# A change to a kernel

A Trainium2 kernel in raw Bass. Each change is traced through the code before it is run; then its result is given, and at the end why.

## The inputs

The reference program's inputs, by name, type and shape:

~~~text
L0_attn_a_hidden_states: float32 [8, 256, 256]
L0_attn_a_wq: float32 [256, 256]
L0_attn_a_wk: float32 [256, 256]
L0_attn_a_wv: float32 [256, 256]
L0_attn_a_wo: float32 [256, 256]
L0_attn_a_bern_u: float32 [1, 16]
L0_attn_b_wq: float32 [256, 3072]
L0_attn_b_wkv_a: float32 [256, 128]
L0_attn_b_wkv_b: float32 [64, 4096]
L0_attn_b_wo: float32 [2048, 256]
L0_attn_b_kv_norm_scale: float32 [64]
L0_ffn_W_gate: float32 [16, 256]
L0_ffn_W_qkv: float32 [768, 256]
~~~

## The kernel

This version passes the check below. Parts that the changes do not touch are left out, as marked.

~~~python
import itertools
from contextlib import ExitStack
import concourse.bass as bass
from concourse import mybir
B, T, D, H = 8, 256, 256, 16
P = 128
NT = T // P
NC = D // P
HD = D // H
NOPE, ROPE, VD, LORA = 128, 64, 128, 64
QH = NOPE + ROPE
SB, RB = T // 10, T // 2
E_TOK = T - RB
KA = SB + RB
KA_PAD = RB + 32
# ... lines 16 to 25 stand in the diff
BIG = 1.0e4
EPS_LN, EPS_RMS = 1e-5, 1e-6
SCALE_B = QH ** -0.5
C_ID, C_MASK = 0, P
C_COS, C_SIN, C_COSK, C_SINK = 2 * P, 2 * P + T, 2 * P + 2 * T, 2 * P + 2 * T + KA_PAD
C_HM = C_SINK + KA_PAD
# ... lines 32 to 37 left out
TX = T + KA_PAD - RB
A_COLS = 5 * D
W_KVA = NOPE
W_ABS = LORA + ROPE
W_PE = W_ABS + H * LORA
# ... lines 43 to 46 left out
GUARD_STEPS = {2: (0, 0), 3: (0, 1), 6: (0, 2), 8: (0, 3), 11: (0, G), 12: (1, 0), 14: (1, 1), 15: (1, 2)}
QT_SLOTS = {10: (0, 1), 11: (2,), 12: (3, 4), 13: (5,), 14: (6,), 15: (7,)}
def hybrid_layers_kernel(nc, x_in, a_wT, a_woT, a_u, f_wT, b_wqn, b_wqp, b_wkT, b_wvT, b_wo, b_wkva,
# ... lines 50 to 56 left out
    with ctx:
        def sb(name, shape, dt=f32, stack=ctx):
            return stack.enter_context(nc.sbuf_tensor(name, shape, dt))
        def sem(name):
            return ctx.enter_context(nc.semaphore(name))
# ... lines 62 to 64 left out
        ident_bf = sb("ident_bf", [P, P], bf16)
        mask_bf = sb("mask_bf", [P, P], bf16)
# ... lines 67 to 79 left out
        q_hi = sb("q_hi", [P, NC, T], f32r)
        q_lo = sb("q_lo", [P, NC, T], f32r)
        q_stack = [sb(f"q_stack{i}", [STK_F, H, T], f32r) for i in range(2)]
        kf_stack = [sb(f"kf_stack{i}", [STK_F, T], f32r) for i in range(3)]
        v_sh = [sb(f"v_sh{i}", [P, NT, VC]) for i in range(3)]
        neg_max = sb("neg_max", [P, 4, NT])
        sums = sb("sums", [P, 4, NT])
        inv_sum = sb("inv_sum", [P, 4, NT])
        weights = sb("weights", [P, 12 * 3 * P])
# ... lines 89 to 95 stand in the diff
        arena = sb("arena", [P, ARENA])
        ident = cst[:, C_ID:C_ID + P]
        probs = weights[:, 0:4 * 3 * P].rearrange("p (h k) -> p h k", h=4)
        probsT = weights[:, 4 * 3 * P:].rearrange("p (h q) -> p h q", h=8)
        ps = [ctx.enter_context(nc.psum_tensor(f"bank{i}", [P, 512], f32)) for i in range(8)]
        ps_s, ps_t, ps_o, ps_a, ps_b = ps[0:3], ps[3:5], ps[5], ps[6], ps[7]
        p1, p2, ps_r = ps[0:2], ps[2:4], ps[4]
        scr_q = [nc.dram_tensor(f"scr_q{i}", [D, T], f32, kind="Internal").ap() for i in range(2)]
        scr_k = [nc.dram_tensor(f"scr_k{i}", [D, KA_PAD], f32, kind="Internal").ap() for i in range(2)]
        s_const = sem("constants_loaded")
# ... lines 106 to 112 stand in the diff
        s_low, s_expo = sem("a_weights_low"), sem("exponent_filled")
# ... lines 114 to 129 stand in the diff
                     qr_dve=4, qr_out=4, qT_ps=8, qT_act=4, qT_dve=4, normed=2 * H, wo_ps=H // 2, scores=H, maxed=H,
                     exp=H, pT_ps=H, copied=H, oT=H // 2, o_ps=H // 2)
        def at(s, name, b, n):
            per = s["per"][name]
            return s[name], b * per + ((s["past"] + 1) * per + n)
# ... lines 135 to 150 left out
        ka_stack = [sb(f"ka_stack{i}", [STK_F, H, KA_PAD], f32r, scope_a) for i in range(2)]
        k_hi = sb("k_hi", [P, NC, KA_PAD], f32r, scope_a)
        k_lo = sb("k_lo", [P, NC, KA_PAD], f32r, scope_a)
# ... lines 154 to 167 left out
        def cut(*shapes):
            lo, views = 0, []
# ... lines 170 to 194 left out
        sa.update(nm=nm, nm_row=nm_row)
# ... lines 196 to 213 left out
        def dve_stats(s, b):
# ... lines 215 to 217 left out
            else:
                v.wait_ge(*at({"f": sa, "b": sf[0], "g": sm}["g" if s is sf[1] else s["kind"]], "x_done", b, 1))
# ... lines 220 to 230 left out
        def dve_normalize(s, b):
            v = nc.vector
            v.wait_ge(*at(s, "rstd", b, 2))
            if s is not sa and b == 0:
                v.wait_ge(*at(sa if s is sf[0] else sf[0] if s is sm else sm, "xT", B - 1, 1))
# ... lines 236 to 241 left out
        def pe_transpose_x(s, b):
            nc.tensor.wait_ge(*at(s, "xn", b, 1))
            for c in range(NC):
                for t in range(NT):
                    last = nc.tensor.transpose(halves(ps_a)[:, c, t * P:(t + 1) * P], xn[:, t, c * P:(c + 1) * P],
                                               ident)
# ... lines 248 to 255 left out
        def act_shift_hi(s, b, o):
            act = nc.scalar
            act.wait_ge(*at(s, "nm_ps", b, o + 1))
            act.wait_ge(*at(s, f"shift{o}", b, 0))
            act.activation(s["nm_row"][0:2 * OCT, 0, o, :].bitcast(f32r), nm_bank(s, b, o), ACT.Copy)\
                .then_inc(s["nm_hi"], 1)
        def dve_shift_lo(s, b, o):
            v = nc.vector
            v.wait_ge(*at(s, "nm_hi", b, o + 1))
            nm_row = s["nm_row"]
            v.tensor_tensor(nm_row[0:2 * OCT, 1, o, :].bitcast(f32r), nm_bank(s, b, o), nm_row[0:2 * OCT, 0, o, :],
                            ALU.subtract).then_inc(s["nm_lo"], 1)
        def sp_put_shift(s, b, o):
# ... lines 269 to 282 stand in the diff
                             part[:, :, :].bitcast(f32)).then_inc(s["q_put"], 16)
        def sp_get_q(s, b, o):
            sp = nc.sync
            sp.wait_ge(*at(s, "q_put", b, 32))
            if s is sf[0] and b < 2:
                sp.wait_ge(*at(sa, "sT_ps", B - 2 + b, (o + 1) * OCT))
# ... lines 289 to 297 stand in the diff
            act.wait_ge(*at(s, "r_ps", b, o))
            act.activation(oT[:, :, :].rearrange("p i q -> p (i q)"), ps_o[:, :], ACT.Copy).then_inc(s["oT"], 1)
        def pe_turn_out(s, b, o):
            for i in range(4):
                last = nc.tensor.transpose(ps_r[:, i * P:(i + 1) * P], oT[:, i // 2, i % 2 * P:(i % 2 + 1) * P], ident)
            last.then_inc(s["r_ps"], 1)
        def dve_quotients(s, b, o):
# ... lines 305 to 308 left out
            v.reciprocal(recip[:, :, :, :].rearrange("p g t j -> p (g t j)"),
                         ps_r[:, :].rearrange("p (n c) -> p n c", c=VC)[:, :, HD]).then_inc(s["y"], 1)
            v.wait_ge(*at(s, "y", b, 3 * o + 1))
            for g in range(2):
                lo = (o * OCT + g * G) * HD
                v.tensor_tensor(y[:, :, lo:lo + G * HD].rearrange("p t (j d) -> p t j d", j=G),
                                halves(ps_r)[:, g, :].rearrange("p (t j c) -> p t j c", t=NT, j=G)[:, :, :, 0:HD],
                                recip[:, g, :, :].unsqueeze(3).to_broadcast([P, NT, G, HD]), ALU.mult).then_inc(s["y"], 1)
# ... lines 317 to 337 left out
        def there(b):
            return 0 <= b < B
        def bank_heads(k):
            oct_, quad, part = k // 6, k % 6 // 3, k % 3
            h = oct_ * OCT + quad * 4
            return (h, 4, 0) if part == 0 else (h + 2 * (part - 1), 2, 1)
        def item_heads(stack, k):
            o, i = divmod(k, 6)
            heads = stack[:, o * OCT:(o + 1) * OCT, :]
            if i < 4:
                return heads.rearrange("p (g j) q -> p g j q", g=2)[:, :, i, :]
            return heads.rearrange("p (g i j) q -> p j g i q", g=2, i=2)[:, :, :, i - 4, P:T]
# ... lines 350 to 355 left out
        def _(sp):
# ... lines 357 to 359 left out
            sp.dma_start(cst[:, 0:C_COS], consts[:, 0:C_COS]).then_inc(s_id, 16)
            sp.dma_start(st_a[:, :, 2 * D:4 * D], a_cols[:, :, 2 * D:4 * D]).then_inc(s_wk, 16)
            sp.dma_start(cst[:, C_COS:C_END], consts[:, C_COS:C_END]).then_inc(s_const, 16)
            sp.dma_start(st_a[:, :, 0:2 * D], a_cols[:, :, 0:2 * D]).then_inc(s_wq, 16)
            sp.dma_start(st_a[:, :, 4 * D:5 * D], a_cols[:, :, 4 * D:5 * D]).then_inc(s_wq, 16)
            sp.dma_start(cst16[:, 0:D + P], consts16).then_inc(s_const, 16)
            sp.dma_start(cst16[:, D + P:D + P + 1], a_u).then_inc(s_const, 16)
            for b in range(1, B):
                sp.dma_start(x_all[:, b * NT * D:(b + 1) * NT * D].rearrange("p (t d) -> p t d", t=NT),
                             x_in[b].rearrange("(t p) d -> p t d", p=P)).then_inc(s_x, 16)
            sp.dma_start(wo_a[:, :, :], a_woT.rearrange("(c p) n -> p c n", p=P)).then_inc(s_w, 16)
            sp.dma_start(st_f, f_cols).then_inc(s_wf, 16)
            sp.dma_start(norm_bc[:, :], b_norm.partition_broadcast(P)).then_inc(s_w, 16)
            begin(sp, sm)
            def put_k(b):
                for o in range(2):
                    sp.wait_ge(*at(sa, f"k_got{o}", b, 0))
                for part, scratch, name in ((k_hi, scr_k[0], "k_hi"), (k_lo, scr_k[1], "k_lo")):
                    sp.wait_ge(*at(sa, name, b, 1))
                    sp.dma_start(scratch.rearrange("(c p) t -> p c t", p=P),
                                 part[:, :, :].bitcast(f32)).then_inc(sa["k_put"], 16)
            def get_k(b, o):
# ... lines 382 to 394 stand in the diff
                if k == 3 and there(b - 1):
                    sp_put_shift(sa, b - 1, 1)
                if k == 6 and there(b + 1):
# ... lines 398 to 406 left out
            def ffn(s, last_layer):
                def store(b):
                    sp.wait_ge(*at(s, "x_done", b, 1))
                    sp.dma_start(out[ds(b, 1)].rearrange("o (t p) d -> p (o t) d", p=P),
# ... lines 411 to 425 left out
            def pieces():
# ... lines 427 to 431 left out
                for c in range(NC):
                    for lo in range(0, H * ROPE, 512):
                        yield (st_pe[:, c, W_ABS + lo:W_ABS + lo + 512],
                               b_wqp.rearrange("(c p) n -> p c n", p=P)[:, c, lo:lo + 512])
# ... lines 436 to 439 left out
            step_f, step_g, piece = ffn(sf[0], False), ffn(sf[1], True), pieces()
            for s, b, k in steps_af():
                (step_a if s is sa else step_f)(b, k)
                if s is not sa and 3 <= b < B - 1 and k % 2 == 1:
                    if (b, k) == (3, 1):
                        sp.wait_ge(*at(sa, "x_done", B - 1, 1))
                    for into, source in itertools.islice(piece, 1 + (b == 3 and k == 1)):
                        sp.dma_start(into, source).then_inc(s_stage, 16)
            for b, k in steps_f():
                step_g(b, k)
            sp.wait_ge(s_out, 16 * B)
        @blk.gpsimd
        def _(pool):
# ... lines 453 to 458 stand in the diff
            y_flat = y[:, :, :].rearrange("p t d -> p (t d)")
            zero = g.to_reg(0.0)
            def rotated(b, n):
                r1, r2, f = (rot1, rot2, q_f) if n == "q" else (krot1, krot2, k_f)
# ... lines 463 to 465 left out
                pool.wait_ge(*at(sa, "q_last" if n == "q" else "e_ps", b, 0))
                g.tensor_tensor(f, r1, r2, ALU.add).then_inc(sa[n + "_f"], 1)
            def low(b, n):
                f, hi, lo = (q_f, q_hi, q_lo) if n == "q" else (k_f, k_hi, k_lo)
                pool.wait_ge(*at(sa, n + "_hi", b, 1))
                pool.wait_ge(*at(sa, n + "_put", b, 0))
                g.tensor_tensor(lo[:, :, :], f, hi[:, :, :].bitcast(f32), ALU.subtract).then_inc(sa[n + "_lo"], 1)
# ... lines 473 to 475 left out
            def clamp(b, o):
                pool.wait_ge(*at(sa, "maxed", b, (o + 1) * OCT))
                g.tensor_scalar(nm[:, o, :], nm[:, o, :], CLAMP, -CLAMP, ALU.min, ALU.max).then_inc(sa["clamped"], 1)
            def guard(b, o, j):
                pool.wait_ge(*at(sa, "exp", b, o * OCT + (2 * j + 1 if j < G else OCT)))
                p = pT[o * G + j] if j < G else psT[:, o, :]
                g.tensor_scalar(p, p, 0.0, None, ALU.max).then_inc(sa["guard"], 1)
            def step_a(b, k):
# ... lines 484 to 501 left out
                if k < 2 and there(b - 2):
                    guard(b - 2, 1, G - 1 + k)
                if k in GUARD_STEPS and there(b - 1):
                    guard(b - 1, *GUARD_STEPS[k])
            def ffn(s):
                def keys_of_f(b):
                    kv_sh = s["gate_room"][-1]
                    pool.wait_ge(*at(s, "k_sel", b, 3))
                    pool.wait_ge(*at(s, "kT_ps", b, 0))
                    g.tensor_copy(k48[:, :, 0:HD], kv_sh).then_inc(s["k48"], 1)
                    pool.wait_ge(*at(s, "k48", b, 1))
# ... lines 513 to 518 stand in the diff
                    pool.wait_ge(*at(s, "exp", b, k + 1))
                    g.affine_select(part, part, [[0, n], [1, P]], ALU.is_ge, zero, base=0, channel_multiplier=-1)\
                        .then_inc(s["causal"], 1)
                def step(b, k):
# ... lines 523 to 570 left out
        def _(act):
# ... lines 572 to 575 left out
            def exp_a(b, k):
                o, j = k // OCT, k % OCT // 2
                act.wait_ge(*at(sa, "sT_ps", b, k + 1))
                wait_since(act, sa, "o_ps", b - 1, o + 1)
                if k % 2 == 0:
                    a.activation(pT[o * G + j], p2[0][:, :], ACT.Exp, scale=-1.0).then_inc(sa["exp"], 1)
                else:
                    a.activation(psT[j * VC:(j + 1) * VC, o, :], p2[1][0:VC, :], ACT.Exp, scale=-1.0)\
                        .then_inc(sa["exp"], 1)
# ... lines 585 to 590 left out
            def step_a(b, k):
                if (b, k) == (-2, 14):
                    act.wait_ge(s_wq, 32)
                    for lo, hi in ((0, 2 * D), (4 * D, 5 * D)):
                        a.activation(a_hi[:, :, lo:hi], st_a[:, :, lo:hi], ACT.Copy).then_inc(s_split, 1)
# ... lines 596 to 600 left out
                if k == 2 and there(b + 1):
                    act.wait_ge(*at(sa, "v_ps", b + 1, 0))
# ... lines 603 to 609 left out
                if k == 9 and there(b + 1):
                    act.wait_ge(*at(sa, "v_ps", b + 1, 1))
# ... lines 612 to 622 left out
                if k == 11 and there(b + 1):
                    act.wait_ge(*at(sa, "tok_ps", b + 1, 1))
                    act.wait_ge(*at(sa, "e_dve", b + 1, 0))
                    a.activation(e_tok[0:H, :], ps_b[0:H, T:2 * T], ACT.Copy).then_inc(sa["e_tok"], 1)
                if k == 13 and there(b + 2):
                    act.wait_ge(*at(sa, "hT", b + 2, 3))
                    act.wait_ge(*at(sa, "x_lo", b + 2, 0))
                    act.wait_ge(*at(sa, "tok_ps", b + 2, 0))
# ... lines 631 to 633 left out
                if k == 15 and there(b + 1):
                    act.wait_ge(*at(sa, "e_dve", b + 1, 1))
                    for i, (lo, hi) in enumerate(((0, 1), (1, RB), (RB, KA))):
                        a.activation(e_row[0:H, lo:hi], e_row[0:H, lo:hi], ACT.Exp, scale=-1.0,
# ... lines 638 to 640 left out
            def ffn(s):
                def exp(b, k):
                    act.wait_ge(*at(s, "sT_ps", b, k + 1))
                    if b == 0:
                        act.wait_ge(*(at(sa, "o_ps", B - 1, 1 + (k >= G)) if s is sf[0] else at(sm, "o_ps", B - 1, H // 2)))
                    wait_since(act, s, "o_ps", b - 1, k // 6 + 1)
# ... lines 647 to 653 stand in the diff
                        act.wait_ge(*at(s, "q_put", b + 1, 0))
                        a.activation(q_hi[:, :, :], halves(ps_b), ACT.Copy).then_inc(s["q_hi"], 1)
                    if k == 3 and there(b - 1):
                        act_shift_hi(s, b - 1, 1)
# ... lines 658 to 665 left out
                        act_out_T(s, b - 1, 0)
                    if k == 11 and there(b + 2):
                        act_x_hi(s, b + 2)
# ... lines 669 to 675 stand in the diff
                return step
            def weights_b(k):
                if k in (1, 2):
                    if k == 1:
                        act.wait_ge(s_stage, 16 * N_STAGED)
                    lo, hi, to = ((0, W_ABS, 0), (W_ABS, W_ABS + H * ROPE, W_PE))[k - 1]
                    a.activation(wb_hi[:, :, to:to + hi - lo], st_pe[:, :, lo:hi], ACT.Copy).then_inc(b_hi, 1)
                if k in range(5, 9):
                    i = k - 5
                    act.wait_ge(b_prep, k)
                    a.activation(wb_hi[:, i // 2, W_ABS + (i % 2) * 512:W_ABS + (i % 2 + 1) * 512],
                                 (ps_a, ps_b)[i % 2][:, :], ACT.Copy).then_inc(b_hi, 1)
# ... lines 688 to 691 left out
            def step_b(b, par, h):
# ... lines 693 to 701 left out
                if h == 9:
                    act.wait_ge(*at(sm, "kT_ps", b, 1))
                    a.activation(kbT[par][:, :], ps_a[:, 0:T], ACT.Copy, scale=-SCALE_B).then_inc(sm["kT"], 1)
                for i in QT_SLOTS.get(h, ()):
                    if i % 2 == 0:
                        act.wait_ge(*at(sm, "qT_ps", b, i + 1))
                        a.activation(qT[par][:, 2 * i:2 * i + 2, :], halves(ps_b), ACT.Copy).then_inc(sm["qT_act"], 1)
            def exps_b(b, h):
                act.wait_ge(*at(sm, "maxed", b, h + 1))
# ... lines 711 to 714 left out
                last.then_inc(sm["exp"], 1)
# ... lines 716 to 748 left out
        def _(dve):
            v = nc.vector
            def link(s, name, b, n, ins, fixed=False):
                ins.then_inc(s[name], 1)
                if fixed:
# ... lines 754 to 762 stand in the diff
                    v.memset(v_big[:, i, :, HD:HD + 1], 1.0).then_inc(s_arena, 1)
                    blocks = v_blk[:, i].rearrange("p g (j c) -> p g j c", j=G)
# ... lines 765 to 781 stand in the diff
                for m in v_sh:
                    v.memset(m[:, :, HD:HD + 1], 1.0).then_inc(s_dfill, 1)
                dve.wait_ge(s_dfill, N_DVE_FILLS)
            def split_a(lo, hi, n):
                dve.wait_ge(s_split, n)
                v.tensor_tensor(a_lo[:, :, lo:hi], st_a[:, :, lo:hi], a_hi[:, :, lo:hi].bitcast(f32),
# ... lines 788 to 794 stand in the diff
            def guard_nan(b, t):
                half = halves(ps_r)[:, t, :]
                dve.wait_ge(*at(sa, "wo_ps", b, NT))
                dve.wait_ge(*at(sa, "x_done", b, 0))
                part = slice(t * D, (t + 1) * D)
                link(sa, "guarded", b, 2 * t + 1, v.tensor_scalar(guard_t[:, part], half, 0.0, None, ALU.max))
                v.scalar_tensor_tensor(guard_z[:, part], half, 0.0, guard_t[:, part],
                                       op0=ALU.min, op1=ALU.add).then_inc(sa["guarded"], 1)
            def guard_inf(b, i):
# ... lines 804 to 808 left out
                else:
                    ins = v.copy_predicated(guard_z, m, (big_pos, big_neg)[i // 2][:, :].to_broadcast([P, NT * D]))
                ins.then_inc(sa["guarded"], 1)
            def maximum_a(b, k):
                dve.wait_ge(*at(sa, "s_ps", b, k + 1))
                if k % OCT == 0:
                    wait_since(dve, sa, "nm_ps", b - 1, k // OCT + 1)
                i = k % OCT * NT
                v.tensor_reduce(nm[:, k // OCT, i:i + NT],
                                p1[k % 2][:, 0:NT * KA_PAD].rearrange("p (t k) -> p t k", t=NT)[:, :, 0:KA], AX.X,
                                ALU.min).then_inc(sa["maxed"], 1)
# ... lines 820 to 837 left out
            def repeat_lo(b):
                dve.wait_ge(*at(sa, "v_ps", b, 0))
# ... lines 840 to 843 left out
            def last_query(b):
                dve.wait_ge(*at(sa, "q_f", b, 1))
                dve.wait_ge(*at(sa, "e_ps", b, 0))
                for c in range(NC):
                    v.tensor_scalar(q_bd[:, c, :], cst[:, C_HM + c * H:C_HM + (c + 1) * H],
                                    q_f[:, c, T - 1:T], None, ALU.mult).then_inc(sa["q_last"], 1)
            def small_values(b):
# ... lines 851 to 853 left out
                for j in range(G):
                    rows = slice(j * VC, j * VC + SB)
# ... lines 856 to 858 left out
            def last_row_least(b):
                dve.wait_ge(*at(sa, "e_ps", b, 1))
# ... lines 861 to 875 left out
            def last_row_gate(b, e, step_n):
# ... lines 877 to 881 left out
                v.scalar_tensor_tensor(b_row[0:H, :], e_tok[0:H, :], e[14], cst16[:, 0:D],
                                       op0=ALU.mult, op1=ALU.mult).then_inc(sa["e_dve"], 1)
            def add_to_values(b):
                dve.wait_ge(*at(sa, "b_ps", b, 1))
                dve.wait_ge(*at(sa, "v_big", b, 1))
                into = v_big[:, b % 3, :, 0:HD]
                v.tensor_tensor(into, into, spread_bank(b).rearrange("p (h d) -> p h d", h=H),
                                ALU.add).then_inc(sa["v_done"], 1)
            def step_a(b, k):
# ... lines 891 to 909 stand in the diff
                    dve.wait_ge(s_const, 48)
                if k in (0, 2) and there(b):
                    last_row(b, k == 2)
# ... lines 913 to 953 left out
            def ffn(s):
                lg, g_s, g_d, g_e, g_eq, g_hot, g_hotv, g_pick, kv_sh = s["gate_room"]
                def maximum(b, k):
                    h, n, t = bank_heads(k)
                    dve.wait_ge(*at(s, "s_ps", b, k + 1))
                    if k % 6 == 0:
                        if s is sf[0] and b == 0:
                            dve.wait_ge(*at(sa, "nm_ps", B - 1, k // 6 + 1))
                        else:
                            wait_since(dve, s, "nm_ps", b - 1, k // 6 + 1)
                    into = s["nm"][:, k // 6, :].rearrange("p (h t) -> p h t", t=NT)[:, h % OCT:h % OCT + n, t]
                    v.tensor_reduce(into, p1[k % 2][:, :].rearrange("p (h k) -> p h k", h=n), AX.X, ALU.max,
                                    negate=True).then_inc(s["maxed"], 1)
# ... lines 967 to 970 left out
                def prepare_f(b, k):
# ... lines 972 to 974 left out
                    elif k == 4:
                        dve.wait_ge(*at(s, "q_hi", b, 1))
                        dve.wait_ge(*at(s, "q_put", b, 0))
                        v.tensor_tensor(q_lo[:, :, :], halves(ps_b), q_hi[:, :, :].bitcast(f32),
                                        ALU.subtract).then_inc(s["q_lo"], 1)
                    elif k == 6:
                        for t, bank in enumerate((ps_a, ps_b)):
                            dve.wait_ge(*at(s, "kg_ps", b, t + 1))
# ... lines 983 to 992 left out
                        pick(0, ps_a[:, 0:D], g_hot).then_inc(s["k_sel"], 1)
                    elif k == 7:
                        pick(1, ps_b[:, 0:D], g_hot).then_inc(s["k_sel"], 1)
                    elif k == 8:
                        dve.wait_ge(*at(s, "k_sel", b, 2))
                        dve.wait_ge(*at(s, "k48", b, 0))
                        v.tensor_reduce(kv_sh, g_pick.rearrange("p t (h d) -> p t d h", h=H), AX.X,
                                        ALU.add).then_inc(s["k_sel"], 1)
# ... lines 1001 to 1103 left out
            def maxima_b(b, h):
                dve.wait_ge(*at(sm, "scores", b, h + 1))
                dve.wait_ge(*at(sm, "pT_ps", b, h - 3))
                for t in range(NT):
                    part = slice(t * P, t * P + (t + 1) * P)
# ... lines 1109 to 1111 left out
                last.then_inc(sm["maxed"], 1)
            def normalize_probs(b, h):
                dve.wait_ge(*at(sm, "exp", b, h + 1))
# ... lines 1115 to 1131 left out
            dve.wait_ge(*at(sf[0], "o_ps", B - 1, 2))
# ... lines 1133 to 1153 left out
                for k in range(STEPS):
                    step_g(b, k)
        @blk.tensor
        def _(pe):
# ... lines 1158 to 1183 stand in the diff
                if (b, o) == (B - 1, 0):
                    pe.wait_ge(*at(sa, "v_done", b, 1))
                transpose(nm_bank(sa, b, o), nm[:, o, :], ident).then_inc(sa["nm_ps"], 1)
            def attend_a(b, o):
                if b + 1 < B:
                    pe.wait_ge(*at(sa, "nm_lo", b + 1, o + 1))
                elif o == 0:
                    pe.wait_ge(*at(sf[0], "nm_lo", 0, 1))
# ... lines 1192 to 1194 left out
                pe.wait_ge(*at(sa, "guard", b, 5 * o + G))
                for i in range(2):
                    for j in range(G):
                        mm(ps_o[j * VC:(j + 1) * VC, i * T:(i + 1) * T], v_big[:, b % 3, o * OCT + i * G + j, :],
                           pT[o * G + j][:, i * T:(i + 1) * T], start=i == 0, stop=False, skip_group_check=True)
            def attend_small(b, o):
                pe.wait_ge(*at(sa, "guard", b, 5 * o + 5))
                for i in range(2):
                    last = mm(ps_o[:, i * T:(i + 1) * T], v_blk[:, b % 3, 2 * o + i, :], psT[:, o, i * T:(i + 1) * T],
                              start=False, stop=True, skip_group_check=True)
                last.then_inc(sa["o_ps"], 1)
            def untranspose_a(b, o):
# ... lines 1207 to 1209 left out
                else:
                    pe.wait_ge(*at(sa, "y", b, 3))
                    if b == B - 1:
                        pe.wait_ge(*at(sf[0], "nm_lo", 0, 2))
# ... lines 1214 to 1220 left out
            def project_y(b, t):
# ... lines 1222 to 1224 left out
                if b == B - 1:
                    pe.wait_ge(*at(sf[0], "nm_lo", 1, 1))
# ... lines 1227 to 1230 left out
            def project_a(b, n, turned, c):
                if c == 0 and n == "k":
                    pe.wait_ge(*(at(sa, "e_dve", b - 1, 1) if turned else at(sa, "x_lo", b, 1)))
                elif c == 0:
                    pe.wait_ge(*at(sa, "k_rot2" if turned else "k_rot1", b, 1))
# ... lines 1236 to 1238 left out
                lo, n_t = (T - RB, KA_PAD) if n == "k" else (0, T)
# ... lines 1240 to 1242 left out
            def values_a(b):
# ... lines 1244 to 1246 left out
                mm3(ps_a[:, D:2 * D], cols(X, P, P), cols(AW, 4 * D, D)).then_inc(sa["v_ps"], 1)
            def last_token(b):
                pe.wait_ge(*at(sa, "q_rot2", b, 1))
                tok = tuple((lambda c, w=w: w[:, c, E_TOK:E_TOK + 1].to_broadcast([P, P])) for w in X)
                mm3(ps_b[:, T:2 * T], tok, cols(AW, 4 * D, D)).then_inc(sa["tok_ps"], 1)
            def last_row(b):
                pe.wait_ge(*at(sa, "e_tok", b, 1))
                pe.wait_ge(*at(sa, "k_f", b, 1))
                pe.wait_ge(*at(sa, "q_last", b, 2))
                for c in range(NC):
                    last = mm(ps_b[0:H, 0:KA_PAD], q_bd[:, c, :], k_f[:, c, :], start=c == 0, stop=c == NC - 1)
                last.then_inc(sa["e_ps"], 1)
            def spread_row(b):
                pe.wait_ge(*at(sa, "e_dve", b, 11))
                if there(b + 1):
                    pe.wait_ge(*at(sa, "k_rot2", b + 1, 1))
                else:
                    pe.wait_ge(*at(sa, "oT", b - 2, 2))
                mm(spread_bank(b), cst16[:, D:D + P], b_row[0:H, :], start=True, stop=True).then_inc(sa["b_ps"], 1)
            def step_a(b, k):
                if (b, k) == (-2, 15):
                    pe.wait_ge(s_low, 1)
                if (b, k) == (-1, 4):
# ... lines 1270 to 1281 stand in the diff
                    project_a(b + 1, *PROJECTED[k])
                if k == 0 and there(b - 2):
                    untranspose_a(b - 2, 0)
# ... lines 1285 to 1310 left out
                    last_row(b + 1)
                if k == 13 and there(b - 1):
                    attend_a(b - 1, 0)
# ... lines 1314 to 1341 stand in the diff
                        pe.wait_ge(*(at(sa, "y", B - 1, 3) if o else at(sa, "oT", B - 2, 2)))
                    elif s is sf[0] and (b, o) == (1, 0):
                        pe.wait_ge(*at(sa, "yT", B - 1, 1))
                    else:
                        wait_since(pe, s, "y", b - 1, 3 * o)
                    transpose(nm_bank(s, b, o), s["nm"][:, o, :], ident).then_inc(s["nm_ps"], 1)
                def attend_f(b, o, part):
                    items = [s["pT"][(STEPS * b + 6 * o + i) % N_PT] for i in range(6)]
                    if part == 0:
                        pe.wait_ge(*(at(sa, "oT", B - 1, 2) if s is sf[0] and (b, o) == (0, 0) else at(s, "oT", b, o)))
                        if o == 0:
                            pe.wait_ge(*at(s, "v_sel", b, 2))
                    pe.wait_ge(*at(s, "causal", b, 6 * o + (6 if part == 2 else 4)))
                    for j in range(G):
                        rows = ps_o[j * VC:(j + 1) * VC, :]
                        if part < 2:
                            half = slice(part * T, (part + 1) * T)
                            last = mm(rows[:, half], v_sh[b % 3][:, 0, :], items[j][:, half], start=part == 0,
                                      stop=False, skip_group_check=True)
                        else:
                            last = mm(rows.rearrange("p (g q) -> p g q", g=2)[:, :, P:T], v_sh[b % 3][:, 1, :],
# ... lines 1363 to 1366 left out
                def untranspose_f(b, o):
                    pe.wait_ge(*at(s, "oT", b, o + 1))
                    pe.wait_ge(*(at(sa, "guarded", B - 1, 4) if s is sf[0] and (b, o) == (0, 0) else at(s, "y", b, 3 * o)))
                    if o == 0 and there(b + 1):
                        pe.wait_ge(*at(s, "nm_lo", b + 1, 1))
                    elif o == 1:
                        pe.wait_ge(*at(s, "nm_lo", b, 2) if not there(b + 1) else at(s, "nm_lo", b + 1, 2))
                    pe_turn_out(s, b, o)
                def project_q(b, c):
                    if c == 0:
                        pe.wait_ge(*at(s, "x_lo", b, 1))
                        pe.wait_ge(*(at(sa, "e_dve", B - 1, 1) if s is sf[0] and b == 0 else at(s, "k_stack", b, 0)))
                    last = mm3(halves(ps_b)[:, c, :], cols(FW, c * P, P), cols(X, 0, T))
                    if c == NC - 1:
                        last.then_inc(s["q_ps"], 1)
                def project_kg(b, t):
                    if t == 1:
                        pe.wait_ge(*at(s, "q_lo", b, 1))
                    mm3((ps_a, ps_b)[t][:, 0:D + H], cols(X, t * P, P), cols(FW, F_K, D + H)).then_inc(s["kg_ps"], 1)
                def prepare_f(b, k):
# ... lines 1387 to 1390 left out
                    elif k == 8:
                        pe.wait_ge(*at(s, "k_sel", b, 1))
                        for t in range(NT):
# ... lines 1394 to 1402 stand in the diff
                        pe.wait_ge(s_fsplit, 2)
                        pe.wait_ge(s_dfill, N_DVE_FILLS)
                    if s is sf[0] and (b, k) == (0, 0):
                        pe.wait_ge(*at(sa, "maxed", B - 1, H))
                    if s is sf[0] and (b, k) == (1, 0):
                        pe.wait_ge(*at(sa, "exp", B - 1, H))
                    if s is sf[1] and (b, k) == (0, 0):
                        pe.wait_ge(*at(sm, "copied", B - 1, H))
                    if s is sf[1] and (b, k) == (1, 0):
# ... lines 1412 to 1420 stand in the diff
                        turn_maxima(b - 1, 1)
                    if k == 8 and there(b):
                        turn_maxima(b, 0)
# ... lines 1424 to 1427 left out
                    if k == 10 and there(b + 2):
                        if s is sf[0] and b == -2:
# ... lines 1430 to 1434 left out
                        else:
                            pe.wait_ge(*at(s, "v_sel", b + 2, -1))
# ... lines 1437 to 1440 left out
            def weights_b(k):
                if k > 7:
                    return
                if k == 0:
                    pe.wait_ge(s_stage, 16 * N_STAGED)
                    pe.wait_ge(*at(sf[0], "k_stack", B - 1, 1))
                    pe.wait_ge(*at(sf[0], "v_sel", B - 1, 1))
# ... lines 1448 to 1467 left out
            def attend_b(b, p):
                pe.wait_ge(*at(sm, "copied", b, 2 * p + 2))
                pe.wait_ge(*at(sm, "oT", b, p))
                for k, (lo, n) in enumerate(((0, T), (T, P))):
                    for j in range(2):
                        last = mm(halves(ps_o)[j * LORA:(j + 1) * LORA, p % 2, T - n:T], kv_tok[b % 2][:, k, 0:LORA],
                                  probsT[:, (2 * p + j) % 8, lo:lo + n], start=k == 0, stop=k == 1,
                                  skip_group_check=True)
# ... lines 1476 to 1571 left out
def constants():
# ... lines 1573 to 1583 left out
    keys = np.concatenate([np.arange(T - RB, T), np.arange(KA_PAD - RB)])
    for lo, table in ((C_COS, np.cos(ang)), (C_SIN, np.sin(ang) * sign),
                      (C_COSK, np.cos(ang[:, keys]) * k_scale), (C_SINK, np.sin(ang[:, keys]) * sign * k_scale)):
# ... lines 1587 to 1637 left out
~~~

## The check

Each version is built for the chip and then run in the instruction-level simulator with its race detector on. The run must end, and the outputs must be finite and agree with the reference within bounds. A version can fail by a data race, a semaphore race, a deadlock, NaN or inf, wrong values, a read of memory that it has not written, or a refusal by the build. The simulator fills memory that was never written with NaN and refuses most reads of bytes that still belong to an earlier tile.

## Change 1, to the kernel above

~~~diff
--- before.py
+++ after.py
@@ -16,10 +16,10 @@
 KA_EVEN = KA + KA % 2
 G = 4
 VC = 32
-STK, STK_F = 96, 98
+STK, LOW, STK_F = 48, 64, 114
 STEPS, OCT, N_PT = 12, 8, 12
 ARENA = 12544
-N_FILLS, N_DVE_FILLS, N_STAGED = 7, 15, 25
+N_DVE_FILLS, N_STAGED = 10, 25
 N_ARENA = 21
 CLAMP = 3.0e38
 FLT_MAX = 3.4028234663852886e38
@@ -89,7 +89,7 @@
         oT = sb("oT", [P, 2, T])
         recip = sb("recip", [P, 2, NT, G])
         y = sb("y", [P, NT, D])
-        k48 = sb("k48", [P, NT, 3 * HD], f32r)
+        k48 = sb("k48", [P, NT, STK_F], f32r)
         norm_bc = sb("norm_bc", [P, LORA])
         sq_sum = sb("sq_sum", [P, NT])
         rms = sb("rms", [P, NT])
@@ -106,7 +106,7 @@
         s_x0, s_x = sem("first_x_loaded"), sem("x_loaded")
         s_wk, s_wq, s_wf, s_id = sem("a_keys_loaded"), sem("a_queries_values_loaded"), sem("f_loaded"), sem("identity_loaded")
         s_w = sem("small_weights_loaded")
-        s_fill = sem("pool_fills_done")
+        s_fill = sem("stack_fills_done")
         s_dfill = sem("dve_fills_done")
         s_arena = sem("arena_initialised")
         s_split, s_fsplit = sem("a_weights_split"), sem("f_weights_split")
@@ -114,16 +114,16 @@
         s_stage = sem("attn_b_weights_staged")
         s_out = sem("out_stored")
         b_prep, b_hi, b_lo, b_mvo, b_mask = sem("b_prep"), sem("b_hi"), sem("b_lo"), sem("b_mvo"), sem("b_mask")
-        TURNED = dict(q_hi=1, q_lo=1, q_put=32, q_got0=48, q_got1=48, nm_ps=2, nm_hi=2, nm_lo=2, shift0=32, shift1=32,
+        TURNED = dict(q_hi=1, q_lo=1, q_put=32, q_got0=96, q_got1=96, nm_ps=2, nm_hi=2, nm_lo=2, shift0=32, shift1=32,
                       o_ps=2, oT=2, r_ps=2, y=6)
         def signals(layer, kind, **own):
             per = dict(stats=4, rstd=2, xn=1, xT=1, x_hi=1, x_lo=1, x_done=1, **own)
             return dict(kind=kind, per=per, past=0, **{n: sem(f"{layer}_{n}") for n in per})
         sa = signals("attn_a", "a", **TURNED, hT=3, q_ps=1, qr_ps=1, q_rot1=1, q_rot2=1, q_f=1, k_ps=1, kr_ps=1,
-                     k_rot1=1, k_rot2=1, k_f=1, k_hi=1, k_lo=1, k_put=32, k_got0=48, k_got1=48, q_last=2, tok_ps=1, e_tok=1, e_ps=1,
+                     k_rot1=1, k_rot2=1, k_f=1, k_hi=1, k_lo=1, k_put=32, k_got0=96, k_got1=96, q_last=2, tok_ps=1, e_tok=1, e_ps=1,
                      e_dve=11, e_exp=3, v_ps=1, v_big=1, v_small=1, b_ps=1, v_done=1, rep=2, s_ps=H, maxed=H,
                      clamped=2, sT_ps=H, exp=H, guard=10, yT_ps=1, yT=1, wo_ps=NT, guarded=8)
-        sf = [signals("ffn", "f", **TURNED, q_ps=1, kg_ps=2, k_sel=3, k48=3, kT_ps=1, k_stack=1, v_ps=1, v_sel=2,
+        sf = [signals("ffn", "f", **TURNED, q_ps=1, kg_ps=2, k_sel=3, k48=4, kT_ps=1, k_stack=1, v_ps=1, v_sel=2,
                       gate=11, gate_exp=1, s_ps=STEPS, maxed=STEPS, sT_ps=STEPS, exp=STEPS, causal=STEPS)]
         sf.append({**sf[0], "past": B})
         sm = signals("attn_b", "b", kva_ps=1, kva=3, rms=2, k_tok=2, kT_ps=1, kT=1, qa_ps=4, qa_out=4, qr_ps=4,
@@ -269,14 +269,14 @@
             sp = nc.sync
             for i, name in enumerate(("nm_hi", "nm_lo")):
                 sp.wait_ge(*at(s, name, b, o + 1))
-                row = STK + i
+                row = LOW + STK + i
                 sp.dma_start(q_stack[b % 2][row:row + 1, o * OCT:(o + 1) * OCT, :].bitcast(f32)
                              .rearrange("o h q -> o (h q)"),
                              s["nm_row"][0:2 * OCT, i, o, :]).then_inc(s[f"shift{o}"], 16)
         def sp_put_q(s, b):
             sp = nc.sync
             for o in range(2):
-                sp.wait_ge(*(at(sa, f"q_got{o}", B - 1, 48) if s is sf[0] and b == 0 else at(s, f"q_got{o}", b, 0)))
+                sp.wait_ge(*(at(sa, f"q_got{o}", B - 1, 96) if s is sf[0] and b == 0 else at(s, f"q_got{o}", b, 0)))
             for part, scratch, name in ((q_hi, scr_q[0], "q_hi"), (q_lo, scr_q[1], "q_lo")):
                 sp.wait_ge(*at(s, name, b, 1))
                 sp.dma_start(scratch.rearrange("(c p) t -> p c t", p=P),
@@ -289,9 +289,11 @@
             else:
                 wait_since(sp, s, "sT_ps", b - 2, (o + 1) * s["per"]["sT_ps"] // 2)
             part = slice(o * OCT, (o + 1) * OCT)
-            for row, hl in enumerate((0, 0, 1)):
-                sp.dma_start(q_stack[b % 2][row * HD:(row + 1) * HD, part, :].bitcast(f32),
-                             scr_q[hl].rearrange("(h d) t -> d h t", d=HD)[:, part, :]).then_inc(s[f"q_got{o}"], 16)
+            for lo in (0, LOW):
+                for row, hl in enumerate((0, 0, 1)):
+                    rows = slice(lo + row * HD, lo + (row + 1) * HD)
+                    sp.dma_start(q_stack[b % 2][rows, part, :].bitcast(f32),
+                                 scr_q[hl].rearrange("(h d) t -> d h t", d=HD)[:, part, :]).then_inc(s[f"q_got{o}"], 16)
         def act_out_T(s, b, o):
             act = nc.scalar
             act.wait_ge(*at(s, "o_ps", b, o + 1))
@@ -382,13 +384,15 @@
                 sp.wait_ge(*at(sa, "k_put", b, 32))
                 wait_since(sp, sa, "sT_ps", b - 2, (o + 1) * OCT)
                 part = slice(o * OCT, (o + 1) * OCT)
-                for row, hl in enumerate((0, 1, 0)):
-                    sp.dma_start(ka_stack[b % 2][row * HD:(row + 1) * HD, part, 0:KA].bitcast(f32),
-                                 scr_k[hl].rearrange("(h d) t -> d h t", d=HD)[:, part, 0:KA])\
-                        .then_inc(sa[f"k_got{o}"], 16)
+                for lo in (0, LOW):
+                    for row, hl in enumerate((0, 1, 0)):
+                        rows = slice(lo + row * HD, lo + (row + 1) * HD)
+                        sp.dma_start(ka_stack[b % 2][rows, part, 0:KA].bitcast(f32),
+                                     scr_k[hl].rearrange("(h d) t -> d h t", d=HD)[:, part, 0:KA])\
+                            .then_inc(sa[f"k_got{o}"], 16)
             def step_a(b, k):
-                if (b, k) in ((-1, 8), (0, 8)):
-                    sp.wait_ge(s_fill, 2 if b < 0 else 4)
+                if (b, k) == (-1, 8):
+                    sp.wait_ge(s_fill, 4)
                 if k == 0 and there(b):
                     sp_get_q(sa, b, 1)
                     get_k(b, 1)
@@ -453,6 +457,9 @@
             g = nc.gpsimd
             g.memset(expo[:, :], -0.5).then_inc(s_expo, 1)
             pool.wait_ge(s_expo, 1)
+            for stack in ka_stack:
+                g.memset(stack[96:STK_F, :, :].bitcast(f32), -1.0).then_inc(s_fill, 1)
+            pool.wait_ge(s_fill, 2)
             def residual(s, b, src, ready):
                 pool.wait_ge(*ready)
                 g.tensor_tensor(x_batch(b), x_batch(b), src, ALU.add).then_inc(s["x_done"], 1)
@@ -513,6 +520,8 @@
                     g.tensor_tensor(k48[:, :, HD:2 * HD], kv_sh, k48[:, :, 0:HD].bitcast(f32),
                                     ALU.subtract).then_inc(s["k48"], 1)
                     g.tensor_copy(k48[:, :, 2 * HD:3 * HD], k48[:, :, 0:HD].bitcast(f32)).then_inc(s["k48"], 1)
+                    pool.wait_ge(*at(s, "k48", b, 3))
+                    g.tensor_copy(k48[:, :, LOW:LOW + STK], k48[:, :, 0:STK].bitcast(f32)).then_inc(s["k48"], 1)
                 def causal(b, k):
                     n = 2 if k % 6 < 4 else 4
                     part = s["pT"][(STEPS * b + k) % N_PT].rearrange("p (h q) -> p h q", h=n)[:, :, 0:P]
@@ -647,7 +656,6 @@
                     a.activation(s["pT"][(STEPS * b + k) % N_PT], p2[k % 2][:, :], ACT.Exp).then_inc(s["exp"], 1)
                 def step(b, k):
                     if s is sf[0] and (b, k) == (-1, 0):
-                        act.wait_ge(s_fill, N_FILLS)
                         act.wait_ge(s_dfill, N_DVE_FILLS)
                     if k == 3 and there(b + 1):
                         act.wait_ge(*at(s, "q_ps", b + 1, 1))
@@ -669,7 +677,7 @@
                     if k == 11 and there(b + 1):
                         act.wait_ge(*at(s, "kT_ps", b + 1, 1))
                         wait_since(act, s, "sT_ps", b - 2, STEPS)
-                        a.activation(kf_stack[(b + 1) % 3][0:3 * HD, :], ps_b[0:3 * HD, 0:T],
+                        a.activation(kf_stack[(b + 1) % 3][:, :], ps_b[0:STK_F, 0:T],
                                      ACT.Copy, scale=HD ** -0.5).then_inc(s["k_stack"], 1)
                     if there(b - 1):
                         exp(b - 1, k)
@@ -754,9 +762,10 @@
                     wait_apart(dve, *at(s, name, b, n))
                 else:
                     dve.wait_ge(*at(s, name, b, n))
-            def fill_stacks(i):
-                v.memset(q_stack[i][0:STK, :, :].bitcast(f32), 0.0).then_inc(s_fill, 1)
-                v.memset(ka_stack[i][0:STK, :, :].bitcast(f32), 0.0).then_inc(s_fill, 1)
+            def fill_pads():
+                dve.wait_ge(s_fill, 2)
+                for stack in ka_stack:
+                    v.memset(stack[0:STK_F, :, KA:KA_PAD].bitcast(f32), 0.0).then_inc(s_fill, 1)
             def fill_values():
                 dve.wait_ge(s_arena, 6)
                 for i in range(3):
@@ -765,17 +774,11 @@
                     for j in range(G):
                         v.memset(blocks[j * VC:j * VC + SB, :, j, HD:HD + 1], 1.0).then_inc(s_arena, 1)
                 dve.wait_ge(s_arena, N_ARENA)
-            def fill_shifts():
-                for stack in ka_stack:
-                    v.memset(stack[STK:STK_F, :, :].bitcast(f32), -1.0).then_inc(s_dfill, 1)
-                dve.wait_ge(s_dfill, 2)
-                for stack in ka_stack:
-                    v.memset(stack[STK:STK_F, :, KA:KA_PAD].bitcast(f32), 0.0).then_inc(s_dfill, 1)
             def fill_for_f():
                 for m in v_sh:
                     v.memset(m[:, :, :], 0.0).then_inc(s_dfill, 1)
-                for stack in kf_stack:
-                    v.memset(stack[STK:STK_F, :].bitcast(f32), 1.0).then_inc(s_dfill, 1)
+                v.memset(k48[:, :, STK:LOW].bitcast(f32), 0.0).then_inc(s_dfill, 1)
+                v.memset(k48[:, :, LOW + STK:STK_F].bitcast(f32), HD ** 0.5).then_inc(s_dfill, 1)
                 v.tensor_copy(ident_bf[:, :], ident).then_inc(s_dfill, 1)
                 v.tensor_copy(mask_bf[:, :], cst[:, C_MASK:C_MASK + P]).then_inc(s_dfill, 1)
                 dve.wait_ge(s_dfill, N_DVE_FILLS - 3)
@@ -788,7 +791,6 @@
                                 ALU.subtract).then_inc(s_low, 1)
             v.memset(big_pos[:, :], BIG)
             v.memset(big_neg[:, :], -BIG)
-            fill_stacks(0)
             for i in range(3):
                 v.memset(v_big[:, i], 0.0).then_inc(s_arena, 1)
                 v.memset(v_blk[:, i], 0.0).then_inc(s_arena, 1)
@@ -891,19 +893,15 @@
                 if (b, k) == (-2, 9):
                     split_a(2 * D, 4 * D, 1)
                 if (b, k) == (-2, 14):
+                    fill_pads()
                     fill_values()
                 if (b, k) == (-2, 15):
                     split_a(0, 2 * D, 2)
                     split_a(4 * D, 5 * D, 3)
-                if (b, k) == (-1, 4):
-                    fill_stacks(1)
-                    fill_shifts()
                 if (b, k) == (-1, 15):
                     dve.wait_ge(s_fsplit, 1)
                     v.tensor_tensor(f_lo[:, :, :], st_f, f_hi[:, :, :].bitcast(f32), ALU.subtract).then_inc(s_fsplit, 1)
                 if (b, k) == (0, 1):
-                    for stack in kf_stack:
-                        v.memset(stack[0:STK, :].bitcast(f32), 0.0).then_inc(s_fill, 1)
                     fill_for_f()
                 if (b, k) == (-1, 1):
                     dve.wait_ge(s_low, 3)
@@ -1158,26 +1156,28 @@
             mm, transpose = nc.tensor.matmul, nc.tensor.transpose
             begin(pe, sa)
             pe.wait_ge(s_id, 16)
-            def scores_a(b, k):
-                if k % OCT == 0:
-                    pe.wait_ge(*at(sa, f"q_got{k // OCT}", b, 48))
-                    pe.wait_ge(*at(sa, f"k_got{k // OCT}", b, 48))
-                pe.wait_ge(*at(sa, "maxed", b, k - 1))
-                for t in range(NT):
-                    last = mm(p1[k % 2][:, t * KA_PAD:t * KA_PAD + KA_EVEN], q_stack[b % 2][0:STK, k, t * P:(t + 1) * P],
-                              ka_stack[b % 2][0:STK, k, 0:KA_EVEN], start=True, stop=True)
-                last.then_inc(sa["s_ps"], 1)
-            def scores_aT(b, k):
+            def scores_a(b, k, t):
+                if t == 0:
+                    if k % OCT == 0:
+                        pe.wait_ge(*at(sa, f"q_got{k // OCT}", b, 96))
+                        pe.wait_ge(*at(sa, f"k_got{k // OCT}", b, 96))
+                    pe.wait_ge(*at(sa, "maxed", b, k - 1))
+                last = mm(p1[k % 2][:, t * KA_PAD:t * KA_PAD + KA_EVEN], q_stack[b % 2][0:STK, k, t * P:(t + 1) * P],
+                          ka_stack[b % 2][0:STK, k, 0:KA_EVEN], start=True, stop=True)
+                if t == NT - 1:
+                    last.then_inc(sa["s_ps"], 1)
+            def scores_aT(b, k, i):
                 o, j = k // OCT, k % OCT // 2
-                if k % OCT == 0:
-                    pe.wait_ge(*at(sa, f"shift{o}", b, 32))
-                pe.wait_ge(*at(sa, "exp", b, k - 1))
+                if i == 0:
+                    if k % OCT == 0:
+                        pe.wait_ge(*at(sa, f"shift{o}", b, 32))
+                    pe.wait_ge(*at(sa, "exp", b, k - 1))
                 rows, keys = (slice(0, P), slice(0, RB)) if k % 2 == 0 else (slice(0, VC), slice(RB, KA_PAD))
-                for i in range(2):
-                    h = o * OCT + i * G + j
-                    last = mm(p2[k % 2][rows, i * T:(i + 1) * T], ka_stack[b % 2][:, h, keys], q_stack[b % 2][:, h, :],
-                              start=True, stop=True)
-                last.then_inc(sa["sT_ps"], 1)
+                h = o * OCT + i * G + j
+                last = mm(p2[k % 2][rows, i * T:(i + 1) * T], ka_stack[b % 2][LOW:STK_F, h, keys],
+                          q_stack[b % 2][LOW:STK_F, h, :], start=True, stop=True)
+                if i == 1:
+                    last.then_inc(sa["sT_ps"], 1)
             def turn_maxima_a(b, o):
                 pe.wait_ge(*at(sa, "clamped", b, o + 1))
                 wait_since(pe, sa, "oT", b - 1, o)
@@ -1270,12 +1270,11 @@
                     pe.wait_ge(s_low, 3)
                 if (b, k) == (-1, 13):
                     pe.wait_ge(s_const, 48)
-                if (b, k) == (1, 0):
-                    pe.wait_ge(s_dfill, 4)
-                if there(b):
-                    scores_a(b, k)
-                if there(b - 1):
-                    scores_aT(b - 1, k)
+                for i in range(2):
+                    if there(b):
+                        scores_a(b, k, i)
+                    if there(b - 1):
+                        scores_aT(b - 1, k, i)
                 if k == 15 and there(b + 2):
                     project_a(b + 2, "k", False, 0)
                 if k in PROJECTED and there(b + 1):
@@ -1314,28 +1313,30 @@
                 if k == 14 and there(b - 1):
                     attend_small(b - 1, 0)
             def ffn(s):
-                def scores_f(b, k):
+                def scores_f(b, k, first):
                     h, n, t = bank_heads(k)
-                    if k == 0:
-                        pe.wait_ge(*at(s, "k_stack", b, 1))
-                    if k % 6 == 0:
-                        pe.wait_ge(*at(s, f"q_got{k // 6}", b, 48))
-                    pe.wait_ge(*at(s, "maxed", b, k - 1))
                     o = p1[k % 2][:, :].rearrange("p (h k) -> p h k", h=n)
-                    mm(o[:, :, t * P:(t + 1) * P], ident_bf[:, :], mask_bf[:, :].unsqueeze(1).to_broadcast([P, n, P]),
-                       start=True, stop=False, skip_group_check=True)
-                    for i in range(n):
+                    if first:
+                        if k == 0:
+                            pe.wait_ge(*at(s, "k_stack", b, 1))
+                        if k % 6 == 0:
+                            pe.wait_ge(*at(s, f"q_got{k // 6}", b, 96))
+                        pe.wait_ge(*at(s, "maxed", b, k - 1))
+                        mm(o[:, :, t * P:(t + 1) * P], ident_bf[:, :], mask_bf[:, :].unsqueeze(1).to_broadcast([P, n, P]),
+                           start=True, stop=False, skip_group_check=True)
+                    for i in (range(1) if first else range(1, n)):
                         last = mm(o[:, i, :], q_stack[b % 2][0:STK, h + i, t * P:(t + 1) * P],
                                   kf_stack[b % 3][0:STK, 0:(t + 1) * P], start=False, stop=i == n - 1,
                                   skip_group_check=True)
-                    last.then_inc(s["s_ps"], 1)
+                    if not first:
+                        last.then_inc(s["s_ps"], 1)
                 def scores_T(b, k):
                     if k % 6 == 0:
                         pe.wait_ge(*at(s, f"shift{k // 6}", b, 32))
                     pe.wait_ge(*at(s, "exp", b, k - 1))
                     kb = 0 if k % 6 < 4 else 1
-                    mm(p2[k % 2][:, :], kf_stack[b % 3][:, kb * P:(kb + 1) * P], item_heads(q_stack[b % 2], k),
-                       start=True, stop=True).then_inc(s["sT_ps"], 1)
+                    mm(p2[k % 2][:, :], kf_stack[b % 3][LOW:STK_F, kb * P:(kb + 1) * P],
+                       item_heads(q_stack[b % 2][LOW:STK_F], k), start=True, stop=True).then_inc(s["sT_ps"], 1)
                 def turn_maxima(b, o):
                     pe.wait_ge(*at(s, "maxed", b, 6 * o + 6))
                     if s is sf[0] and b == 0:
@@ -1394,9 +1395,9 @@
                             last = mm3(halves(ps_a)[:, t, :], cols(X, t * P, P), cols(FW, F_V, D))
                         last.then_inc(s["v_ps"], 1)
                     elif k == 10:
-                        pe.wait_ge(*at(s, "k48", b, 3))
+                        pe.wait_ge(*at(s, "k48", b, 4))
                         for t in range(NT):
-                            last = transpose(ps_b[0:3 * HD, t * P:(t + 1) * P], k48[:, t, :].bitcast(f32), ident)
+                            last = transpose(ps_b[0:STK_F, t * P:(t + 1) * P], k48[:, t, :].bitcast(f32), ident)
                         last.then_inc(s["kT_ps"], 1)
                 def step(b, k):
                     if s is sf[0] and (b, k) == (-1, 0):
@@ -1412,9 +1413,11 @@
                         pe.wait_ge(*at(sm, "x_done", B - 1, 1))
                         pe.wait_ge(*at(sm, "oT", B - 1, H // 2))
                     if there(b):
-                        scores_f(b, k)
+                        scores_f(b, k, True)
                     if there(b - 1):
                         scores_T(b - 1, k)
+                    if there(b):
+                        scores_f(b, k, False)
                     if k in (0, 6) and there(b - 2):
                         untranspose_f(b - 2, k // 6)
                     if k == 2 and there(b - 1):
~~~

### Trace

1. Hunks in order.
- Constants: `STK, LOW, STK_F = 48, 64, 114`; `N_FILLS` goes, `N_DVE_FILLS` becomes 10.
- `k48` widens to 114 columns.
- Semaphores: `s_fill` renamed; `q_got`/`k_got` per batch 48 → 96; `k48` 3 → 4.
- SP: shift rows become 112 and 113; `sp_put_q` waits 96; `sp_get_q` and `get_k` make six DMAs each, to rows 0–47 and 64–111; one `s_fill` wait of 4 at (-1,8).
- Pool: memset of `ka_stack[96:114]`; a fourth `k48` copy.
- ACT: the `s_fill` wait is dropped; `kf_stack` is written on all 114 rows.
- DVE: `fill_stacks`, `fill_shifts` and the `kf_stack` fills go; `fill_pads` and two `k48` memsets come.
- PE: scores use rows 0:48 and transposed scores rows 64:114, interleaved; the `s_dfill` 4 wait goes; the transpose into `ps_b` has 114 rows.

2. `q_stack` is no longer memset. Does any read meet unwritten rows? `scores_a` reads `[0:STK]`, rows 0–47: three DMAs of `HD`=16 rows at 0, 16, 32. `scores_aT` reads `[LOW:STK_F]`, rows 64–113: DMAs at 64, 80, 96, ending at 111, plus `row = LOW + STK + i` = 112, 113. All heads come through `part` for o=0,1, and all 256 columns are copied. Rows 48–63 are in neither read. PE waits `q_got` 96 = 6·16 and `shift` 32 = 2·16, both full counts. Every row read has a writer.

3. `ka_stack`: the DMAs write columns 0:KA, 0–152. The score reads `0:KA_EVEN`=154, and the odd transposed item reads `slice(RB, KA_PAD)`, 128–159. Columns 153–159 come from `stack[0:STK_F, :, KA:KA_PAD]` set to 0.0. Rows 112–113, columns 0–152, hold Pool's -1.0. Pool's memset also covers rows 96–111, which DMA later replaces. Order: `fill_pads` has `dve.wait_ge(s_fill, 2)`, so the overlap of rows 96–113 with the pad columns is Pool first, DVE second. SP then waits `s_fill` 4 before anything it issues after (-1,8).

4. Can `s_fill` be met by the wrong increments? Pool adds 2; DVE adds 2 only after seeing 2. So 2 means both Pool memsets and 4 means all four. Pool's own wait on 2 cannot be filled by DVE. The old two-stage wait (2, then 4 at (0,8)) becomes one stronger wait. The exact step of the first `get_k(0, 0)` is in left-out lines; the old wait guarding stack 0 sat at the same (-1,8), so its place is kept.

5. The removed PE wait `s_dfill` 4 at (1,0) covered the -1 rows and pads. They are now ordered by fill → SP wait → DMA → `k_got` → PE, and both stacks are filled before either stack's DMAs. `scores_aT(0,0,·)` runs at step (1,0), after `scores_a(0,·)` waited `k_got`. That replaces the removed wait.

6. DVE counts in `fill_for_f`: three `v_sh` memsets, two `k48` memsets, two copies give 7, and the wait is `N_DVE_FILLS - 3` = 7. Three ones-memsets make 10. PE and ACT wait 10 at f's (-1,0). The old total 4+3+3+2+3 = 15 agrees with the old constant.

7. `k48` layout: columns 0–47 are hi, lo, hi; 48–63 zero; 64–111 the copy; 112–113 `HD ** 0.5` = 4.0. Pool's fourth copy waits `k48` 3, so its three sources have landed. Pool and DVE write disjoint columns. The PE transpose waits `k48` 4 and, earlier, `s_dfill` 10, so all 114 columns are written. ACT's scale of 0.25 turns 4.0 into the 1.0 formerly memset into `kf_stack`. The pairing with q's hi, hi, lo is unchanged. Batch reuse: `kT_ps` at (b,0) orders the previous transpose before the first rewrite.

8. `ps_b[0:STK_F, ...]` now touches all four quadrants. Earlier readers, such as `pick(1, ps_b[:, 0:D], ...)`, lead through `k_sel` 3 to `k48`. The next overwrite, `project_q`, waits `k_stack` (b,0). ACT reads 114 partitions from 0, legal, and waits `kT_ps`. With the `s_fill` wait gone, ACT writes the whole `kf_stack`, so nothing else initialises it and there is no write to order against. Rewriting `kf_stack[(b+1)%3]` waits `sT_ps` of b-2, the same slot.

9. Row tiles: K=48 at partition 0 and K=50 at partition 64, both ends of each product agreeing. The Trainium skill's PSUM page warns that TensorE writes from different row tiles into one bank collide. `scores_a` writes `p1` = banks 0,1 and `scores_aT` writes `p2` = banks 2,3, so the interleaved pairs never share a bank. In `scores_f`, the mask matmul uses all 128 rows and the K=48 ones rows 0–47 of the same bank; is that such a pair? Their rows overlap, so they are not disjoint row tiles, and the tensor engine page states that matmuls start and end in program order.

10. `scores_f` split: first trip is the mask plus `range(1)`, i=0; later `range(1, n)` with n = 4 or 2, never empty. `stop` falls on i=n-1, and only the second half posts `s_ps`. Between the halves `scores_T` starts in bank 2 or 3, so its `start=True` clears no bits of bank 0 or 1. In `scores_a`, `s_ps` comes at t=1 = NT-1; in `scores_aT`, `sT_ps` at i=1. Counts stay H per batch. Slot waits stand at t=0 and i=0, before the first write of each bank.

11. Could interleaving deadlock? `s_ps(b,k)` now stands behind `exp(b-1,k-1)` and, at k=0 or half-way, a shift. For f at (b,6): `turn_maxima(b-1,1)` is at k==2 and the ACT shift at k==3, both earlier. For k=0, `turn_maxima(b,0)` ran at k==8 of the previous batch. `exp(b-1,k-1)` is in ACT's step k-1 and needs `sT_ps(b-1,k-1)`, already issued. In A, SP puts shift 1 at k==3 for use at k=8. The DVE placement of `dve_shift_lo` is left out; the printed neighbours show no cycle.

12. Reuse of `q_stack[b % 2]`: SP waits `sT_ps` of b-2. `scores_a(b-2)` was issued a batch before those matmuls, and matmuls end in order, so both row groups are free. For f's b=0,1 the wait on `sT_ps` B-2+b covers A's last readers.

13. `sp_put_q` and the PE waits all say 96; `put_k` uses (b,0), which scales with the table. Space: `k48` grows by 2·66·4 = 528 bytes per partition; the total cannot be formed. `item_heads(q_stack[b % 2][LOW:STK_F], k)` slices dim 0 only, keeping the legal partition step.

14. Weighing: no printed line yields a fault. The riskiest new access is the read of `ka_stack[LOW:STK_F]` with its constant rows, closed by `sp.wait_ge(s_fill, 4)` ahead of the DMAs that PE awaits. Residual doubt lies in the one-step-tighter PE order and left-out code. A pass is expected.

Verdict before the run: it passes the check (chance of passing: 80 in 100).

### Result

The version passed the check. It also gave the right result on a Trainium2 chip.

## Why change 1 passed

A near version failed with a data race:

~~~text
RaceCondition: Serialization hazard (Pool instruction with Q7 core 0 writing SBUF partitions 96-111 then Pool instruction with Q7 core 6 writing SBUF partitions 96-111): the earlier instruction is Pool instruction #7 and engine Pool is only synchronized with Pool instructions through #5 when the current instruction issues; two Q7 cores both reading, or both writing, the same 16 SBUF partitions at the same time can corrupt data and hang the Pool engine (seen on trn2 hardware). Make the Pool engine wait for the earlier instruction's completion before it issues the current one.
Earlier instruction:
[cut]
~~~

From that version to this one:

~~~diff
--- before.py
+++ after.py
@@ -460,4 +460,5 @@
             for stack in ka_stack:
                 g.memset(stack[96:STK_F, :, :].bitcast(f32), -1.0).then_inc(s_fill, 1)
+            pool.wait_ge(s_fill, 2)
             def residual(s, b, src, ready):
                 pool.wait_ge(*ready)
~~~

The easiest place to break was the new Pool memset, `g.memset(stack[96:STK_F, :, :].bitcast(f32), -1.0)`. A Pool compute instruction counts its Q7 cores from the operand's start partition, so here core 0 writes partitions 96–111 and core 1 writes 112–113. A Pool instruction starting at partition 0 gives 96–111 to core 6.

Nothing in Pool's queue makes core 6 of the next instruction wait for core 0 of the earlier one. The Trainium skill says that consecutive Pool instructions are no barrier between cores.

`pool.wait_ge(s_fill, 2)` supplies the order. Both memsets carry `.then_inc(s_fill, 1)`, and DVE adds its own increments only after seeing 2, so the value 2 means that both Pool memsets have completed.

The near version differs only by lacking that wait. Its message names core 0 and then core 6 on partitions 96–111, the earlier instruction being #7 with Pool synchronized only through #5. Likely #7 is one of these memsets and #5 the `expo` memset, which `pool.wait_ge(s_expo, 1)` covers. The later instruction is cut from the message.

DVE's `dve.wait_ge(s_fill, 2)` and SP's wait for 4 hold DVE and SP, not Pool. The hazard on trn2 is stated by the message, whose core 0 on partitions 96–111 agrees with the rule on counting cores.

The trace in hindsight. The forecast was right, but the decisive risk was never examined. Step 4 named "Pool's own wait on 2" and checked only its count; no step asked which Q7 cores serve a start of 96. Step 14 named SP's wait for 4 as the closing line instead.

Step 11 is false: "`exp(b-1,k-1)` is in ACT's step k-1". PE's wait has count `k - 1`, met by the exponential of step k-2, since step k's own completion is count `k + 1`. The dependency is looser than stated, so its conclusion stands. The same step's `turn_maxima(b,0)` for k=0 should read `turn_maxima(b-1,0)`: the shift that step (b,0) awaits belongs to batch b-1, whose maxima are turned at step (b-1,8).

Steps 4, 5 and 11 leaned on left-out lines: where `get_k` and `dve_shift_lo` are called. The pass settles the deadlock and space doubts.

To carry over. When a Pool instruction on an operand starting at a partition other than 0 is added, map its Q7 cores from that start and check that Pool itself waits for its completion before a Pool instruction with another start touches the same partitions.
